# Element type of the on-chip id rows that feed the one-hot compare, and the load that fills them

A Trainium2 kernel in raw Bass, reviewed for correctness before it was run.

## The reference

~~~python
import numpy as np
import jax
import jax.numpy as jnp
def _softmax(x, axis=-1):
    return jax.nn.softmax(x, axis=axis)
def _gelu(x):
    return jax.nn.gelu(x, approximate=True)
def _silu(x):
    return jax.nn.silu(x)
def _sigmoid(x):
    return jax.nn.sigmoid(x)
def _layernorm(x, axis=-1, eps=1e-05):
    m = jnp.mean(x, axis=axis, keepdims=True)
    v = jnp.var(x, axis=axis, keepdims=True)
    return (x - m) / jnp.sqrt(v + eps)
def _scatter_add(tgt, idx, src, axis=0):
    return tgt.at[idx].add(src)
def _segment_sum(src, seg, n):
    return jax.ops.segment_sum(src, seg, n)
kernel_name = 'mk_dlrm_tower_d1_rec_r8_c4142b'
def setup_inputs(seed: int=0):
    np.random.seed(seed)
    _w = jnp.asarray
    def _rec_inputs():
        import jax
        import jax.numpy as jnp
        _tk = jax.random.key(seed)
        dense_ctx = jax.random.normal(jax.random.fold_in(_tk, 190), (2048, 16), jnp.float32)
        ids = jnp.stack([jax.random.randint(jax.random.fold_in(_tk, 200 + f), (2048,), 0, v, jnp.int32) for f, v in enumerate([1250, 1250, 125000, 1250, 1000, 1000, 12500, 1250, 1000, 12500, 1000, 1000, 12500, 1250, 1250, 1250, 12500, 1000, 12500, 12500, 1000, 12500, 1250, 1000, 1000, 1000, 12500])], axis=1)
        tbl_0 = 0.05 * jax.random.normal(jax.random.fold_in(_tk, 500 + 0), (1250, 128), jnp.float32)
        tbl_1 = 0.05 * jax.random.normal(jax.random.fold_in(_tk, 500 + 1), (1250, 128), jnp.float32)
        tbl_2 = 0.05 * jax.random.normal(jax.random.fold_in(_tk, 500 + 2), (125000, 128), jnp.float32)
        tbl_3 = 0.05 * jax.random.normal(jax.random.fold_in(_tk, 500 + 3), (1250, 128), jnp.float32)
        tbl_4 = 0.05 * jax.random.normal(jax.random.fold_in(_tk, 500 + 4), (1000, 128), jnp.float32)
        tbl_5 = 0.05 * jax.random.normal(jax.random.fold_in(_tk, 500 + 5), (1000, 128), jnp.float32)
        tbl_6 = 0.05 * jax.random.normal(jax.random.fold_in(_tk, 500 + 6), (12500, 128), jnp.float32)
        tbl_7 = 0.05 * jax.random.normal(jax.random.fold_in(_tk, 500 + 7), (1250, 128), jnp.float32)
        tbl_8 = 0.05 * jax.random.normal(jax.random.fold_in(_tk, 500 + 8), (1000, 128), jnp.float32)
        tbl_9 = 0.05 * jax.random.normal(jax.random.fold_in(_tk, 500 + 9), (12500, 128), jnp.float32)
        tbl_10 = 0.05 * jax.random.normal(jax.random.fold_in(_tk, 500 + 10), (1000, 128), jnp.float32)
        tbl_11 = 0.05 * jax.random.normal(jax.random.fold_in(_tk, 500 + 11), (1000, 128), jnp.float32)
        tbl_12 = 0.05 * jax.random.normal(jax.random.fold_in(_tk, 500 + 12), (12500, 128), jnp.float32)
        tbl_13 = 0.05 * jax.random.normal(jax.random.fold_in(_tk, 500 + 13), (1250, 128), jnp.float32)
        tbl_14 = 0.05 * jax.random.normal(jax.random.fold_in(_tk, 500 + 14), (1250, 128), jnp.float32)
        tbl_15 = 0.05 * jax.random.normal(jax.random.fold_in(_tk, 500 + 15), (1250, 128), jnp.float32)
        tbl_16 = 0.05 * jax.random.normal(jax.random.fold_in(_tk, 500 + 16), (12500, 128), jnp.float32)
        tbl_17 = 0.05 * jax.random.normal(jax.random.fold_in(_tk, 500 + 17), (1000, 128), jnp.float32)
        tbl_18 = 0.05 * jax.random.normal(jax.random.fold_in(_tk, 500 + 18), (12500, 128), jnp.float32)
        tbl_19 = 0.05 * jax.random.normal(jax.random.fold_in(_tk, 500 + 19), (12500, 128), jnp.float32)
        tbl_20 = 0.05 * jax.random.normal(jax.random.fold_in(_tk, 500 + 20), (1000, 128), jnp.float32)
        tbl_21 = 0.05 * jax.random.normal(jax.random.fold_in(_tk, 500 + 21), (12500, 128), jnp.float32)
        tbl_22 = 0.05 * jax.random.normal(jax.random.fold_in(_tk, 500 + 22), (1250, 128), jnp.float32)
        tbl_23 = 0.05 * jax.random.normal(jax.random.fold_in(_tk, 500 + 23), (1000, 128), jnp.float32)
        tbl_24 = 0.05 * jax.random.normal(jax.random.fold_in(_tk, 500 + 24), (1000, 128), jnp.float32)
        tbl_25 = 0.05 * jax.random.normal(jax.random.fold_in(_tk, 500 + 25), (1000, 128), jnp.float32)
        tbl_26 = 0.05 * jax.random.normal(jax.random.fold_in(_tk, 500 + 26), (12500, 128), jnp.float32)
        _rk = jax.random.fold_in(_tk, 7)
        W_top1 = 0.0521996 * jax.random.normal(jax.random.fold_in(_tk, 801), (367, 512), jnp.float32)
        W_top2 = 0.0441942 * jax.random.normal(jax.random.fold_in(_tk, 802), (512, 256), jnp.float32)
        W_top3 = 0.0625 * jax.random.normal(jax.random.fold_in(_tk, 803), (256, 1), jnp.float32)
        b_top1 = jnp.zeros((512,), jnp.float32)
        b_top2 = jnp.zeros((256,), jnp.float32)
        return (dense_ctx, ids, tbl_0, tbl_1, tbl_2, tbl_3, tbl_4, tbl_5, tbl_6, tbl_7, tbl_8, tbl_9, tbl_10, tbl_11, tbl_12, tbl_13, tbl_14, tbl_15, tbl_16, tbl_17, tbl_18, tbl_19, tbl_20, tbl_21, tbl_22, tbl_23, tbl_24, tbl_25, tbl_26, W_top1, b_top1, W_top2, b_top2, W_top3)
    dense_ctx, ids, tbl_0, tbl_1, tbl_2, tbl_3, tbl_4, tbl_5, tbl_6, tbl_7, tbl_8, tbl_9, tbl_10, tbl_11, tbl_12, tbl_13, tbl_14, tbl_15, tbl_16, tbl_17, tbl_18, tbl_19, tbl_20, tbl_21, tbl_22, tbl_23, tbl_24, tbl_25, tbl_26, W_top1, b_top1, W_top2, b_top2, W_top3 = _rec_inputs()
    def _L0_rec_setup():
        import jax, jax.numpy as jnp
        import numpy as np
        def _tri_indices(num_feas):
            return np.array([i * num_feas + j for j in range(1, num_feas) for i in range(j)], dtype=np.int32)
        key = jax.random.key(seed)
        batch, num_feas, embed_dim = (2048, 27, 128)
        inputs = jax.random.normal(key, (batch, num_feas, embed_dim), dtype=jnp.float32)
        return {'inputs': inputs, 'num_feas': num_feas}
    _L0_rec_all = _L0_rec_setup()
    _L0_rec_in = {k: v for k, v in _L0_rec_all.items() if k in ()}
    del _L0_rec_all
    return {'dense_ctx': dense_ctx, 'ids': ids, 'tbl_0': tbl_0, 'tbl_1': tbl_1, 'tbl_2': tbl_2, 'tbl_3': tbl_3, 'tbl_4': tbl_4, 'tbl_5': tbl_5, 'tbl_6': tbl_6, 'tbl_7': tbl_7, 'tbl_8': tbl_8, 'tbl_9': tbl_9, 'tbl_10': tbl_10, 'tbl_11': tbl_11, 'tbl_12': tbl_12, 'tbl_13': tbl_13, 'tbl_14': tbl_14, 'tbl_15': tbl_15, 'tbl_16': tbl_16, 'tbl_17': tbl_17, 'tbl_18': tbl_18, 'tbl_19': tbl_19, 'tbl_20': tbl_20, 'tbl_21': tbl_21, 'tbl_22': tbl_22, 'tbl_23': tbl_23, 'tbl_24': tbl_24, 'tbl_25': tbl_25, 'tbl_26': tbl_26, 'W_top1': W_top1, 'b_top1': b_top1, 'W_top2': W_top2, 'b_top2': b_top2, 'W_top3': W_top3}
def reference(dense_ctx, ids, tbl_0, tbl_1, tbl_2, tbl_3, tbl_4, tbl_5, tbl_6, tbl_7, tbl_8, tbl_9, tbl_10, tbl_11, tbl_12, tbl_13, tbl_14, tbl_15, tbl_16, tbl_17, tbl_18, tbl_19, tbl_20, tbl_21, tbl_22, tbl_23, tbl_24, tbl_25, tbl_26, W_top1, b_top1, W_top2, b_top2, W_top3):
    import jax
    import jax.numpy as jnp
    def _L0_rec_ref(inputs, num_feas):
        import jax, jax.numpy as jnp
        import numpy as np
        def _tri_indices(num_feas):
            return np.array([i * num_feas + j for j in range(1, num_feas) for i in range(j)], dtype=np.int32)
        dot = jnp.einsum('bnd,bmd->bnm', inputs, inputs)
        idx = jnp.asarray(_tri_indices(num_feas))
        flat = dot.reshape(inputs.shape[0], num_feas * num_feas)
        return flat[:, idx]
    e = jnp.stack([tbl_0[ids[:, 0]], tbl_1[ids[:, 1]], tbl_2[ids[:, 2]], tbl_3[ids[:, 3]], tbl_4[ids[:, 4]], tbl_5[ids[:, 5]], tbl_6[ids[:, 6]], tbl_7[ids[:, 7]], tbl_8[ids[:, 8]], tbl_9[ids[:, 9]], tbl_10[ids[:, 10]], tbl_11[ids[:, 11]], tbl_12[ids[:, 12]], tbl_13[ids[:, 13]], tbl_14[ids[:, 14]], tbl_15[ids[:, 15]], tbl_16[ids[:, 16]], tbl_17[ids[:, 17]], tbl_18[ids[:, 18]], tbl_19[ids[:, 19]], tbl_20[ids[:, 20]], tbl_21[ids[:, 21]], tbl_22[ids[:, 22]], tbl_23[ids[:, 23]], tbl_24[ids[:, 24]], tbl_25[ids[:, 25]], tbl_26[ids[:, 26]]], axis=1)
    z = _L0_rec_ref(e, 27)
    z = z.reshape(z.shape[0], -1)
    h = jnp.concatenate([z, dense_ctx], axis=1)
    h = jnp.maximum(h @ W_top1 + b_top1, 0.0)
    h = jnp.maximum(h @ W_top2 + b_top2, 0.0)
    y = h @ W_top3
    return y
_drawn_inputs = setup_inputs
def setup_inputs(seed=0):
    import zlib
    import numpy as np
    out = dict(_drawn_inputs(seed))
    spreads = {'b_top1': (0.0, 0.1), 'b_top2': (0.0, 0.1)}
    factors = {}
    for name, (base, spread) in spreads.items():
        noise = np.random.default_rng([zlib.crc32(name.encode()), seed]).standard_normal(out[name].shape)
        drawn = base * np.exp(spread * noise) if base else spread * noise
        out[name] = jnp.asarray(drawn.astype(out[name].dtype))
    for name, factor in factors.items():
        out[name] = (out[name] * factor).astype(out[name].dtype)
    return out
~~~

## The kernel before

This version passed the check below.

~~~python
import concourse.bass as bass
from concourse import mybir
from contextlib import ExitStack
import numpy as np
P = 128
FEATURES = 27
DIM = 128
DENSE = 16
HALVES = 2
N_ONE_HOT = 9
def feature_order(table_rows):
    smallest = sorted(range(len(table_rows)), key=lambda f: (table_rows[f], f))[:N_ONE_HOT]
    one_hot = sorted(smallest)
    return [f for f in range(len(table_rows)) if f not in one_hot], one_hot
def pair_rows(order):
    rows = []
    for j in range(1, len(order)):
        for i in range(j):
            lo, hi = min(order[i], order[j]), max(order[i], order[j])
            rows.append(hi * (hi - 1) // 2 + lo)
    return rows
def build(nc, dense, ids, ids_t, tables, w1, b1, w2, b2, w3, out):
    f32, f32r, i32 = mybir.dt.float32, mybir.dt.float32r, mybir.dt.int32
    ALU, ACT = mybir.AluOpType, mybir.ActivationFunctionType
    batch = ids.shape[0]
    MACRO = HALVES * P
    MACROS = batch // MACRO
    gathered, one_hot = feature_order([t.shape[0] for t in tables])
    NG, NO = len(gathered), len(one_hot)
    CHUNKS = 8
    ROWS_P = tables[one_hot[0]].shape[0] // CHUNKS
    HID1, HID2 = w2.shape
    SLOTS = 32
    NJ = FEATURES - 1
    QUADS = P // 4
    BANK = 512
    QB = BANK // (4 * NJ)
    GB = QUADS // QB
    PAIRS = FEATURES * NJ // 2
    K1 = PAIRS + DENSE + 1
    KC = -(-K1 // P)
    K_LAST = K1 - (KC - 1) * P
    N1, N2 = HID1 // P, HID2 // P
    XP, GP, OHR = 3, 3, 8
    TB = -(-NG // 4)
    OB = -(-NO // 2)
    UPM = 2 * TB + OB
    GPM = 2 * GB
    OPM = NO * CHUNKS
    assert UPM % XP == 0 and OPM % OHR == 0 and QUADS % QB == 0
    ctx = ExitStack()
    with ctx:
        def sb(name, shape, dt=f32):
            return ctx.enter_context(nc.sbuf_tensor(name, shape, dt))
        def sem(name):
            return ctx.enter_context(nc.semaphore(name))
        ident = sb("ident", [P, P])
        row_number = sb("row_number", [P, CHUNKS])
        stage = [sb(f"stage{s}", [P, CHUNKS, DIM]) for s in range(2)]
        table_hi = [sb(f"table_hi{k}", [P, CHUNKS, DIM], f32r) for k in range(NO)]
        table_lo = [sb(f"table_lo{k}", [P, CHUNKS, DIM], f32r) for k in range(NO)]
        index = [sb(f"index{h}", [P, FEATURES], i32) for h in range(HALVES)]
        rows = [sb(f"rows{h}", [P, NG * DIM]) for h in range(HALVES)]
        id_rows = sb("id_rows", [P, NO, MACRO], i32)
        hot = [sb(f"hot{s}", [P, MACRO], f32r) for s in range(OHR)]
        emb = [sb(f"emb{h}", [P, QUADS, 4, SLOTS]) for h in range(HALVES)]
        gram = [sb(f"gram{h}", [P, NJ, QUADS]) for h in range(HALVES)]
        byj = sb("byj", [P, HALVES, NJ, SLOTS])
        feats = sb("feats", [P, HALVES, K1])
        feats_t = sb("feats_t", [P, KC, MACRO])
        w1_sb = sb("w1_sb", [P, KC, HID1])
        w2_sb = sb("w2_sb", [P, N1, HID2])
        b2_sb = sb("b2_sb", [P, N2])
        w3_sb = sb("w3_sb", [P, N2])
        h1 = sb("h1", [P, N1, MACRO])
        h2 = sb("h2", [P, N2, MACRO])
        y_row = sb("y_row", [1, MACRO])
        look = [ctx.enter_context(nc.psum_tensor(f"look{i}", [P, BANK], f32)) for i in range(XP)]
        prod = [ctx.enter_context(nc.psum_tensor(f"prod{i}", [P, BANK], f32)) for i in range(GP)]
        mlp = [ctx.enter_context(nc.psum_tensor(f"mlp{i}", [P, BANK], f32)) for i in range(2)]
        zeroed = sem("zeroed")
        consts_made = sem("consts_made")
        pads_set = sem("pads_set")
        weights_in = sem("weights_in")
        stage_in = [sem(f"stage_in{s}") for s in range(2)]
        hi_made = sem("hi_made")
        lo_made = sem("lo_made")
        index_in = [sem(f"index_in{h}") for h in range(HALVES)]
        gather_open = sem("gather_open")
        rows_in = [sem(f"rows_in{h}") for h in range(HALVES)]
        ids_in = sem("ids_in")
        hot_made = sem("hot_made")
        hot_used = sem("hot_used")
        turned_rows = sem("turned_rows")
        look_read = sem("look_read")
        prod_full = sem("prod_full")
        prod_read_a = sem("prod_read_a")
        prod_read_v = sem("prod_read_v")
        blocks_turned = sem("blocks_turned")
        pairs_packed = sem("pairs_packed")
        dense_in = sem("dense_in")
        turned_full = sem("turned_full")
        turned_read = sem("turned_read")
        l1_full, l1_read = sem("l1_full"), sem("l1_read")
        l2_full, l2_read = sem("l2_full"), sem("l2_read")
        l3_full, l3_read = sem("l3_full"), sem("l3_read")
        y_out = sem("y_out")
        N_WEIGHTS = KC + 4
        block = ctx.enter_context(nc.Block())
        def is_first(m):
            return isinstance(m, int) and m == 0
        def bank_before(g):
            return g - GP if g >= GP else max(x for x in range(GPM) if x % GP == g % GP) - GPM
        def over_macros(engine, body):
            body(0)
            body(1)
            with engine.Fori(2, MACROS) as m:
                body(m)
        @block.sync
        def _(sp):
            def load_index(m, h):
                if not is_first(m):
                    sp.wait_ge(rows_in[h], m * (16 * NG))
                sp.dma_start(index[h][:, :], ids[bass.ds(m * MACRO + h * P, P), :]).then_inc(index_in[h], 16)
            def load_ids(m):
                if not is_first(m):
                    sp.wait_ge(hot_made, m * OPM)
                at = 0
                while at < NO:
                    n = 1
                    while at + n < NO and one_hot[at + n] == one_hot[at] + n:
                        n += 1
                    src = ids_t[one_hot[at]:one_hot[at] + n, bass.ds(m * MACRO, MACRO)]
                    sp.dma_start(id_rows[0:ROWS_P, at:at + n, :],
                                 src.rearrange("(o f) b -> o f b", o=1).broadcast_to([ROWS_P, n, MACRO])
                                 ).then_inc(ids_in, 16)
                    at += n
            def store_y(m):
                sp.wait_ge(l3_read, m + 1)
                sp.dma_start(out[bass.ds(m * MACRO, MACRO), :].rearrange("b o -> o b"),
                             y_row[0:1, :]).then_inc(y_out, 16)
            load_index(0, 0)
            load_index(0, 1)
            load_ids(0)
            for k in range(NO):
                if k >= 2:
                    sp.wait_ge(lo_made, k - 1)
                sp.dma_start(stage[k % 2][0:ROWS_P, :, :],
                             tables[one_hot[k]].rearrange("(p c) d -> p c d", c=CHUNKS)
                             ).then_inc(stage_in[k % 2], 16)
            load_ids(1)
            load_index(1, 0)
            load_index(1, 1)
            with sp.Fori(2, MACROS) as m:
                load_ids(m)
                load_index(m, 0)
                load_index(m, 1)
                store_y(m - 2)
            store_y(MACROS - 2)
            store_y(MACROS - 1)
            sp.wait_ge(y_out, 16 * MACROS)
        @block.gpsimd
        def _(pool):
            nc.gpsimd.memset(ident[:, :], 0.0).then_inc(zeroed, 1)
            nc.gpsimd.iota(row_number[:, :], pattern=[[1, CHUNKS]], base=0, channel_multiplier=CHUNKS,
                           allow_small_or_imprecise_dtypes=True).then_inc(consts_made, 1)
            pool.wait_ge(zeroed, 1)
            nc.gpsimd.affine_select(out=ident[:, :], in_=ident[:, :], compare_op=ALU.not_equal, fill=1.0,
                                    base=0, pattern=[[-1, P]], channel_multiplier=1).then_inc(consts_made, 1)
            def gather_macro(m):
                for h in range(HALVES):
                    pool.wait_ge(index_in[h], m * 16 + 16)
                    if not is_first(m):
                        pool.wait_ge(turned_rows, (m - 1) * (2 * TB) + (h + 1) * TB)
                    pool.sem_inc(gather_open, 1)
                    for g, f in enumerate(gathered):
                        nc.gpsimd.indirect_dma_start(
                            out=rows[h][:, g * DIM:(g + 1) * DIM], out_offset=None, in_=tables[f],
                            in_offset=bass.IndirectOffsetOnAxis(ap=index[h][:, f:f + 1], axis=0),
                        ).then_inc(rows_in[h], 16)
            over_macros(pool, gather_macro)
        @block.tensor
        def _(pe):
            pe.wait_ge(consts_made, 2)
            def open_look(m, u):
                if not (is_first(m) and u < XP):
                    pe.wait_ge(look_read, m * UPM + (u - XP + 1))
                return look[u % XP]
            def turn_rows(m, h, u):
                pe.wait_ge(rows_in[h], m * (16 * NG) + 16 * NG)
                for t in range(TB):
                    bank = open_look(m, u + t)
                    n = min(4, NG - 4 * t)
                    for g in range(n):
                        at = (4 * t + g) * DIM
                        last = nc.tensor.transpose(bank[:, g * P:(g + 1) * P], rows[h][:, at:at + DIM], ident[:, :])
                    last.then_inc(turned_rows, 1)
            def look_up(m, u):
                for k in range(NO):
                    if k % 2 == 0:
                        bank = open_look(m, u + k // 2)
                    if is_first(m):
                        pe.wait_ge(lo_made, k + 1)
                    dst = bank[:, (k % 2) * MACRO:(k % 2) * MACRO + MACRO]
                    for c in range(CHUNKS):
                        x = k * CHUNKS + c
                        pe.wait_ge(hot_made, m * OPM + (x + 1))
                        nc.tensor.matmul(dst, table_hi[k][0:ROWS_P, c, :], hot[x % OHR][0:ROWS_P, :],
                                         start=(c == 0), stop=False)
                        nc.tensor.matmul(dst, table_lo[k][0:ROWS_P, c, :], hot[x % OHR][0:ROWS_P, :],
                                         start=False, stop=(c == CHUNKS - 1)).then_inc(hot_used, 1)
            def products(m, h, first_bank, last_bank):
                for b in range(first_bank, last_bank):
                    g = h * GB + b
                    if not (is_first(m) and g < GP):
                        pe.wait_ge(prod_read_a, m * GPM + (bank_before(g) + 1))
                        pe.wait_ge(prod_read_v, m * GPM + (bank_before(g) + 1))
                    for i in range(QB):
                        q = b * QB + i
                        last = nc.tensor.matmul(prod[g % GP][:, i * 4 * NJ:(i + 1) * 4 * NJ],
                                                emb[h][:, q, :, :].rearrange("d s f -> d (s f)"),
                                                emb[h][:, q, :, 1:FEATURES],
                                                start=True, stop=True)
                    last.then_inc(prod_full, 1)
            def turn_feats(m):
                pe.wait_ge(pairs_packed, m)
                pe.wait_ge(dense_in, m * 16)
                for c in range(KC):
                    if c == 2 and not (isinstance(m, int) and m == 1):
                        pe.wait_ge(l3_read, m - 1)
                    n = min(P, K1 - c * P)
                    for h in range(HALVES):
                        at = (c % 2) * MACRO + h * P
                        last = nc.tensor.transpose(mlp[c // 2][0:n, at:at + P], feats[:, h, c * P:c * P + n], ident[:, :])
                    if c % 2 == 1 or c == KC - 1:
                        last.then_inc(turned_full, 1)
            def layer1(m):
                pe.wait_ge(turned_read, m * 2)
                for n in range(N1):
                    bank = mlp[n // 2]
                    for c in range(KC):
                        k = P if c < KC - 1 else K_LAST
                        last = nc.tensor.matmul(bank[:, (n % 2) * MACRO:(n % 2 + 1) * MACRO],
                                                w1_sb[0:k, c, n * P:(n + 1) * P], feats_t[0:k, c, :],
                                                start=(c == 0), stop=(c == KC - 1))
                    if n % 2 == 1:
                        last.then_inc(l1_full, 1)
            def layer2(m):
                pe.wait_ge(l1_read, m * 2)
                for n in range(N2):
                    for c in range(N1):
                        last = nc.tensor.matmul(mlp[0][:, n * MACRO:(n + 1) * MACRO],
                                                w2_sb[:, c, n * P:(n + 1) * P], h1[:, c, :],
                                                start=(c == 0), stop=(c == N1 - 1))
                last.then_inc(l2_full, 1)
            def layer3(m):
                pe.wait_ge(l2_read, m)
                for c in range(N2):
                    last = nc.tensor.matmul(mlp[1][0:1, 0:MACRO], w3_sb[:, c:c + 1], h2[:, c, :],
                                            start=(c == 0), stop=(c == N2 - 1))
                last.then_inc(l3_full, 1)
            def macro(m):
                first = is_first(m)
                if first:
                    look_up(m, 0)
                    turn_rows(m, 0, OB)
                else:
                    turn_rows(m, 0, 0)
                    look_up(m, TB)
                    turn_feats(m)
                turn_rows(m, 1, TB + OB)
                if first:
                    pe.wait_ge(pads_set, 2)
                pe.wait_ge(look_read, m * UPM + TB + OB)
                products(m, 0, 0, GB)
                if not first:
                    if isinstance(m, int):
                        pe.wait_ge(weights_in, 16 * N_WEIGHTS)
                    layer1(m)
                pe.wait_ge(look_read, m * UPM + UPM)
                products(m, 1, 0, GB // 2)
                if not first:
                    layer2(m)
                products(m, 1, GB // 2, GB)
                if not first:
                    layer3(m)
            over_macros(pe, macro)
            turn_feats(MACROS)
            layer1(MACROS)
            layer2(MACROS)
            layer3(MACROS)
        def block_of(g, s):
            return prod[g % GP][32 * s:32 * s + 32, 0:QB * 4 * NJ].rearrange(
                "p (q s j) -> p q s j", q=QB, s=4)[:, :, s, :]
        def block_to(h, b, s):
            return gram[h][32 * s:32 * s + 32, :, b * QB:(b + 1) * QB].rearrange("p j q -> p q j")
        @block.scalar
        def _(act):
            for c in range(KC):
                n = P if c < KC - 1 else K_LAST - 1
                act.dma_start(w1_sb[0:n, c, :], w1[c * P:c * P + n, :]).then_inc(weights_in, 16)
            act.dma_start(w1_sb[K_LAST - 1:K_LAST, KC - 1, :], b1).then_inc(weights_in, 16)
            act.dma_start(w2_sb[:, :, :], w2.rearrange("(c p) n -> p c n", p=P)).then_inc(weights_in, 16)
            act.dma_start(b2_sb[:, :], b2).then_inc(weights_in, 16)
            act.dma_start(w3_sb[:, :], w3).then_inc(weights_in, 16)
            def load_dense(m):
                if not is_first(m):
                    act.wait_ge(turned_full, m * 2)
                act.dma_start(feats[:, :, PAIRS:PAIRS + DENSE],
                              dense[bass.ds(m * MACRO, MACRO), :].rearrange("(h p) e -> p h e", p=P)
                              ).then_inc(dense_in, 16)
            load_dense(0)
            for k in range(NO):
                act.wait_ge(stage_in[k % 2], 16 * (k // 2 + 1))
                nc.scalar.copy(table_hi[k][0:ROWS_P, :, :], stage[k % 2][0:ROWS_P, :, :]).then_inc(hi_made, 1)
            def copy_turned(m, h, u):
                if not is_first(m):
                    act.wait_ge(prod_full, (m - 1) * GPM + (h + 1) * GB)
                for t in range(TB):
                    n = min(4, NG - 4 * t)
                    act.wait_ge(turned_rows, m * (2 * TB) + (h * TB + t + 1))
                    nc.scalar.copy(emb[h][:, :, :, 4 * t:4 * t + n].rearrange("p q s f -> p f s q"),
                                   look[(u + t) % XP][:, 0:n * P].rearrange("p (f s q) -> p f s q", s=4, q=QUADS)
                                   ).then_inc(look_read, 1)
            def pack(j):
                at = j * (j - 1) // 2
                return nc.scalar.copy(feats[:, :, at:at + j], byj[:, :, j - 1, 0:j])
            def pack_some(m, first, last):
                for j in range(first, last):
                    if j == 1:
                        act.wait_ge(blocks_turned, m * 2)
                        if not (isinstance(m, int) and m == 1):
                            act.wait_ge(turned_full, (m - 1) * 2)
                    done = pack(j)
                    if j == NJ:
                        done.then_inc(pairs_packed, 1)
            def copy_looked_up(m, u):
                if not is_first(m):
                    act.wait_ge(prod_full, m * GPM)
                for o in range(OB):
                    if not is_first(m):
                        per = -(-NJ // OB)
                        pack_some(m, 1 + o * per, min(1 + (o + 1) * per, NJ + 1))
                    n = min(2, NO - 2 * o)
                    act.wait_ge(hot_used, m * OPM + (2 * o + n) * CHUNKS)
                    at = NG + 2 * o
                    src = look[(u + o) % XP][:, 0:n * MACRO].rearrange("p (f h s q) -> p f h s q", f=n, h=HALVES, s=4)
                    for h in range(HALVES):
                        done = nc.scalar.copy(emb[h][:, :, :, at:at + n].rearrange("p q s f -> p f s q"), src[:, :, h, :, :])
                    done.then_inc(look_read, 1)
            def copy_blocks(m, h, first_bank, last_bank):
                if first_bank == 0 and not is_first(m):
                    act.wait_ge(blocks_turned, m * 2 + (h - 1))
                for b in range(first_bank, last_bank):
                    act.wait_ge(prod_full, m * GPM + (h * GB + b + 1))
                    nc.scalar.copy(block_to(h, b, 0), block_of(h * GB + b, 0))
                    nc.scalar.copy(block_to(h, b, 1), block_of(h * GB + b, 1)).then_inc(prod_read_a, 1)
            def relu1(m):
                for i in range(2):
                    act.wait_ge(l1_full, m * 2 + (i - 1))
                    nc.scalar.activation(h1[:, 2 * i:2 * i + 2, :].rearrange("p n b -> p (n b)"),
                                         mlp[i][:, :], ACT.Relu).then_inc(l1_read, 1)
            def relu2(m):
                act.wait_ge(l2_full, m)
                for n in range(N2):
                    done = nc.scalar.activation(h2[:, n, :], mlp[0][:, n * MACRO:(n + 1) * MACRO], ACT.Relu,
                                                bias=b2_sb[:, n:n + 1])
                done.then_inc(l2_read, 1)
            def macro(m):
                first = is_first(m)
                if first:
                    copy_looked_up(m, 0)
                    copy_turned(m, 0, OB)
                else:
                    copy_turned(m, 0, 0)
                    copy_looked_up(m, TB)
                copy_turned(m, 1, TB + OB)
                copy_blocks(m, 0, 0, GB)
                if not first:
                    load_dense(m)
                    if isinstance(m, int):
                        act.wait_ge(weights_in, 16 * N_WEIGHTS)
                    relu1(m)
                copy_blocks(m, 1, 0, GB // 2)
                if not first:
                    relu2(m)
                copy_blocks(m, 1, GB // 2, GB)
            over_macros(act, macro)
            pack_some(MACROS, 1, NJ + 1)
            relu1(MACROS)
            relu2(MACROS)
        @block.vector
        def _(dve):
            nc.vector.memset(emb[0][:, :, :, FEATURES:SLOTS], 0.0)
            nc.vector.memset(emb[1][:, :, :, FEATURES:SLOTS], 0.0).then_inc(pads_set, 1)
            nc.vector.memset(feats[:, :, K1 - 1:K1], 1.0).then_inc(pads_set, 1)
            dve.wait_ge(consts_made, 2)
            def id_loads():
                return sum(1 for k in range(NO) if k == 0 or one_hot[k] != one_hot[k - 1] + 1)
            def make_hot(m):
                dve.wait_ge(ids_in, m * (16 * id_loads()) + 16 * id_loads())
                for k in range(NO):
                    if is_first(m):
                        dve.wait_ge(hi_made, k + 1)
                        nc.vector.tensor_tensor(table_lo[k][0:ROWS_P, :, :], stage[k % 2][0:ROWS_P, :, :],
                                                table_hi[k][0:ROWS_P, :, :].bitcast(f32),
                                                ALU.subtract).then_inc(lo_made, 1)
                    for c in range(CHUNKS):
                        x = k * CHUNKS + c
                        if not (is_first(m) and x < OHR):
                            dve.wait_ge(hot_used, m * OPM + (x - OHR + 1))
                        nc.vector.tensor_scalar(hot[x % OHR][0:ROWS_P, :], id_rows[0:ROWS_P, k, :],
                                                row_number[0:ROWS_P, c:c + 1], None,
                                                ALU.is_equal).then_inc(hot_made, 1)
            def copy_feats_t(m):
                dve.wait_ge(turned_full, m * 2 - 1)
                nc.vector.tensor_copy(feats_t[:, 0:2, :].rearrange("p c b -> p (c b)"), mlp[0][:, :]).then_inc(turned_read, 1)
                dve.wait_ge(turned_full, m * 2)
                nc.vector.tensor_copy(feats_t[0:K_LAST, 2, :], mlp[1][0:K_LAST, 0:MACRO]).then_inc(turned_read, 1)
            def copy_blocks(m, h):
                for b in range(GB):
                    dve.wait_ge(prod_full, m * GPM + (h * GB + b + 1))
                    nc.vector.tensor_copy(block_to(h, b, 2), block_of(h * GB + b, 2))
                    nc.vector.tensor_copy(block_to(h, b, 3), block_of(h * GB + b, 3)).then_inc(prod_read_v, 1)
            def turn_blocks(m, h):
                dve.wait_ge(prod_read_a, m * GPM + (h + 1) * GB)
                dve.wait_ge(prod_read_v, m * GPM + (h + 1) * GB)
                if h == 0 and not is_first(m):
                    dve.wait_ge(pairs_packed, m)
                nc.vector.transpose(byj[:, h, :, :].rearrange("p j i -> p (j i)"),
                                    gram[h][:, :, :].rearrange("p j q -> p (j q)")).then_inc(blocks_turned, 1)
            def copy_y(m, first):
                if not first:
                    dve.wait_ge(y_out, (m - 1) * 16)
                dve.wait_ge(l3_full, m)
                nc.vector.tensor_copy(y_row[0:1, :], mlp[1][0:1, 0:MACRO]).then_inc(l3_read, 1)
            def macro(m):
                make_hot(m)
                if not is_first(m):
                    copy_feats_t(m)
                copy_blocks(m, 0)
                turn_blocks(m, 0)
                copy_blocks(m, 1)
                turn_blocks(m, 1)
                if not is_first(m):
                    copy_y(m, isinstance(m, int))
            over_macros(dve, macro)
            copy_feats_t(MACROS)
            copy_y(MACROS, False)
def kernel(**inputs):
    import concourse.bacc as bacc
    from concourse.bass_utils import run_bass_kernel_spmd
    nc = bacc.Bacc("TRN2", target_bir_lowering=False, num_devices=1)
    arrays = {}
    def give(name, array):
        array = np.ascontiguousarray(array)
        arrays[f"in_{name}"] = array
        return nc.dram_tensor(f"in_{name}", array.shape, mybir.dt.from_np(array.dtype), kind="ExternalInput").ap()
    tables = [np.asarray(inputs[f"tbl_{f}"]) for f in range(FEATURES)]
    gathered, one_hot = feature_order([t.shape[0] for t in tables])
    w1 = np.asarray(inputs["W_top1"])
    pairs = FEATURES * (FEATURES - 1) // 2
    rows = pair_rows(gathered + one_hot) + list(range(pairs, w1.shape[0]))
    ids = np.asarray(inputs["ids"])
    out = nc.dram_tensor("out_0", (ids.shape[0], 1), mybir.dt.float32, kind="ExternalOutput").ap()
    build(nc, give("dense", inputs["dense_ctx"]), give("ids", ids), give("ids_t", ids.T),
          [give(f"tbl_{f}", t) for f, t in enumerate(tables)],
          give("w1", w1[rows]), give("b1", np.asarray(inputs["b_top1"]).reshape(1, -1)),
          give("w2", inputs["W_top2"]), give("b2", np.asarray(inputs["b_top2"]).reshape(-1, P).T),
          give("w3", np.asarray(inputs["W_top3"]).reshape(-1, P).T), out)
    return run_bass_kernel_spmd(nc, [arrays], core_ids=[0]).results[0]["out_0"]
~~~

## The change

The nine smallest tables are looked up by matmul with one-hot columns, which VectorE makes by comparing broadcast ids with a float32 row number. This version holds the ids in a float32 tile, so that both operands of the compare and its result are 4-byte floating types. The SP queue still moves the int32 words without a casting DMA, by viewing the destination as int32. Schedule, semaphores and tile sizes stay as they were.

~~~diff
--- before.py
+++ after.py
@@ -60,9 +60,9 @@
         table_hi = [sb(f"table_hi{k}", [P, CHUNKS, DIM], f32r) for k in range(NO)]
         table_lo = [sb(f"table_lo{k}", [P, CHUNKS, DIM], f32r) for k in range(NO)]
         index = [sb(f"index{h}", [P, FEATURES], i32) for h in range(HALVES)]
         rows = [sb(f"rows{h}", [P, NG * DIM]) for h in range(HALVES)]
-        id_rows = sb("id_rows", [P, NO, MACRO], i32)
+        id_rows = sb("id_rows", [P, NO, MACRO], f32)
         hot = [sb(f"hot{s}", [P, MACRO], f32r) for s in range(OHR)]
         emb = [sb(f"emb{h}", [P, QUADS, 4, SLOTS]) for h in range(HALVES)]
         gram = [sb(f"gram{h}", [P, NJ, QUADS]) for h in range(HALVES)]
         byj = sb("byj", [P, HALVES, NJ, SLOTS])
@@ -130,9 +130,9 @@
                     n = 1
                     while at + n < NO and one_hot[at + n] == one_hot[at] + n:
                         n += 1
                     src = ids_t[one_hot[at]:one_hot[at] + n, bass.ds(m * MACRO, MACRO)]
-                    sp.dma_start(id_rows[0:ROWS_P, at:at + n, :],
+                    sp.dma_start(id_rows[0:ROWS_P, at:at + n, :].bitcast(i32),
                                  src.rearrange("(o f) b -> o f b", o=1).broadcast_to([ROWS_P, n, MACRO])
                                  ).then_inc(ids_in, 16)
                     at += n
             def store_y(m):
~~~

## The check

The check is the build for the chip, then a run in the instruction-level simulator with its race detector on. The run must end, and the outputs must be finite and agree with the reference within bounds. The ways it can end:

A. it passes
B. a data race: two accesses to the same memory (SBUF, PSUM or DRAM) that nothing orders, a PSUM bank conflict among them
C. a semaphore race: a wait that different increments can meet, or an increment or clear that is not ordered with a wait and can change what the wait sees
D. deadlock or hang: instructions wait on each other for ever, whether the build finds the cycle, the simulator stops, or the run times out
E. NaN or inf turns up in an output or on the way
F. wrong values: finite, but they differ from the reference by more than the check allows
G. a read of memory that was never written or still holds another tile's data, or an access out of bounds
H. the build refuses the kernel: no space, an operand or instruction that the hardware rules do not allow, or a check of the builder such as low-precision accumulation
I. the chip stops the program with an error

## The review, before the run

**What changed.** `id_rows` is declared `f32` instead of `i32`, and the `load_ids` destination becomes `id_rows[0:ROWS_P, at:at + n, :].bitcast(i32)`. The only other user is `make_hot`, whose text is unchanged. The tile keeps its 9 × 256 × 4 bytes per partition.

**Build.** The DMA is int32 to int32, so no cast is asked of the SP queue. `.bitcast` on a sliced access pattern is already used in `table_hi[k][0:ROWS_P, :, :].bitcast(f32)`. `tensor_scalar` with float32 input, float32 `[P,1]` scalar and f32r output is plain. No refusal is expected.

**Ordering of `id_rows`.**
- The one-hot features are 4, 5, 8, 10, 11, 17, 20, 23, 24. They form six runs, so each macro makes six DMAs and 96 counts.
- `make_hot` waits for `m * (16 * id_loads()) + 16 * id_loads()` with `id_loads()` = 6, which matches.
- Reload is held by `sp.wait_ge(hot_made, m * OPM)` with OPM = 72, that is after the last compare of macro m-1. Safe.

**Other buffers.**
- `hot[x % OHR]` is guarded by `hot_used` at x - 7, unchanged.
- The `look`, `prod` and `mlp` banks, `emb`, `gram`, `byj` and `feats` keep waits that passed before.
- Only partitions 0 to 124 of `id_rows` are written, and only `[0:ROWS_P]` is read, with ROWS_P = 1000 / 8 = 125. No unwritten read appears.

**Values: the least trusted place.** The compare is `nc.vector.tensor_scalar(hot[...], id_rows[0:ROWS_P, k, :], row_number[0:ROWS_P, c:c + 1], None, ALU.is_equal)`.

The Trainium skill's page on DVE scalar operands and state says that the engine converts a stream element according to its dtype on load. With an int32 tile, the word 417 became 417.0. With a float32 tile, the same word 0x000001A1 is already taken as a float, and no conversion happens.

`kernel()` still passes `give("ids_t", ids.T)` as int32, and the DMA copies words unchanged. So id 417 is read as 417 × 2^-149, about 5.8e-43. The largest id, 999, is about 1.4e-42.

`row_number` is a float32 tile filled by `iota` with 8p + c, so it holds 0.0, 1.0, ..., 999.0 on the 125 partitions used. At p = 52, c = 1 it holds 417.0, and 5.8e-43 is not equal to it. Only id 0 (all bits zero) finds its row. If subnormals were flushed, every id would match row 0 instead, which is equally wrong.

The one-hot columns are therefore zero for about 999 of 1000 ids. The hi and lo matmuls write zeros to `look`, which `copy_looked_up` copies into `emb`. Nine of 27 embeddings are zero for almost every example. Of 351 pair products, only the 153 between the 18 gathered features survive, and 198 become zero. Every number stays finite.

**Size of the error.**
- A pair product has standard deviation 0.0025 × √128 ≈ 0.028.
- Losing 198 of them moves a layer-1 preactivation by about √198 × 0.028 × 0.052 ≈ 0.021.
- The preactivation's own spread is about 0.23, mostly from `dense_ctx` and the bias.
- After both relus this leaves roughly 7 to 8 percent of the RMS of y, across nearly all 2048 rows.
- A float32 kernel that splits its tables into hi and lo parts should agree far more closely than that. The only way to pass is a very loose bound.

**Numerics otherwise.** The gathered path, the biases and the three layers are untouched.

Chances: A 4, B 1, C 1, D 1, E 1, F 90, G 1, H 1, I 0.

Forecast: F

## The result

The version gave wrong values.

~~~text
output 0 (2048, 1): relative error 9.175e-02 (under 2e-2 is asked for); farthest at (202, 0): 0.02496623620390892 for 0.05939287692308426
~~~

## Why

The fault is a value conversion that was replaced by a change of name. Before the change, `id_rows` was an `i32` tile, and `make_hot` read it with `nc.vector.tensor_scalar(hot[x % OHR][0:ROWS_P, :], id_rows[0:ROWS_P, k, :], ...)`. VectorE took the dtype from that operand, so the word of id 417 became 417.0 before `ALU.is_equal` compared it with the float32 `row_number`.

After the change, `id_rows = sb("id_rows", [P, NO, MACRO], f32)` tells VectorE that the words are already floats. The load writes to `id_rows[0:ROWS_P, at:at + n, :].bitcast(i32)`, and `kernel()` still passes `give("ids_t", ids.T)`, whose source is int32. Both sides of the DMA are int32, so the words arrive unchanged. No instruction between the load and the compare turns an integer into a float.

The word of id n therefore reads as n × 2^-149. For 999, the largest id of a 1000-row table, that is about 1.4e-42. `row_number` holds 8p + c, the whole numbers from 0.0 to 999.0 on the 125 partitions used. Only id 0, with all bits clear, meets its own row.

If the compare keeps such values as subnormals, then for nearly every example and each of the nine one-hot tables, all eight `hot` tiles hold zero in that column. The matmuls over `table_hi` and `table_lo` write zero to the `look` bank, and `copy_looked_up` puts it in `emb`. Of the 351 pair products, the 198 that involve a one-hot table then become zero in nearly every example. All numbers stay finite, and no semaphore count moves.

The size is of the order that the message shows. A pair product has standard deviation of about 0.028. Losing 198 of them moves a layer-1 preactivation by about 0.021, against a spread of about 0.23. That ratio is about 9 percent at layer 1, and the bias of layer 2 lowers it somewhat on the way to y. The tool printed `relative error 9.175e-02` where under 2e-2 was asked for.

One repair is to restore the two changed lines: declare `id_rows` as `i32` and drop `.bitcast(i32)`. That is exactly the version before the change, which passed the check, so this repair rests on a run. It cures the fault, because the compare again reads integers under an integer dtype. Of the two lines, the declaration carries the fault. The bitcast on the load lets the raw words into a float tile without a dtype mismatch.

Other cures are possible, none of them run. One keeps the float tile and reads it as `id_rows[0:ROWS_P, k, :].bitcast(i32)` in `make_hot`. Another passes `ids_t` from the host as float32 and drops the bitcast, which is exact for ids below 1000. Dropping only the bitcast would ask the SP queue for a casting DMA, which the Trainium skill's page on DMA bandwidth and descriptors allows only from GpSimd.

The evidence does not settle whether the simulator compared the tiny values as subnormals or flushed them to zero. Flushing would make every id select row 0, so that 198 products would be wrong instead of missing. A rough estimate then gives an error about √2 larger, and the printed number does not decide between the two. No dump of `hot` or `emb` is shown.

## On a chip

The fault would do harm on a chip too: the one-hot columns would be wrong, and finite wrong values would come out with no error. This rests on the code and on the Trainium skill's page on DVE scalar operands and state, by which the engine converts a stream element according to its declared dtype; no chip run is shown.

## The review in hindsight

The review was right. The deciding step was to follow one word from the host to the compare: it noted that `kernel()` still passes int32 ids, that the DMA copies words unchanged, and that 0x000001A1 read as float32 is 417 × 2^-149. It then put that value beside the 417.0 that `iota` leaves at p = 52, c = 1.

It also checked whether the damage was large enough to fail, which mattered because only nine embeddings are lost and the dense inputs dominate layer 1. One step there was not shown. Its figures, 0.021 over 0.23, give about 9 percent at layer 1, and it wrote "roughly 7 to 8 percent of the RMS of y" without saying what lowers the ratio. The bias of layer 2 does: its spread of 0.1 stands beside about 0.17 from the matmul, which gives about 7.6 percent. The run printed 9.175e-02, and the forecast did not depend on the difference.

## What to carry to other kernels

When a tile's dtype changes, check every reader and writer of it, because the engine converts by the dtype of the operand it is given. A bitcast on the write side with a plain read on the other side moves bits and drops the conversion. Follow one concrete value from the host array to the instruction that uses it. Here the fault left shapes, sizes and semaphore counts as they were and yielded finite numbers, so the check met it in the comparison with the reference. Other words, such as the integer -1, would read as NaN.
